# A change to a kernel

A Trainium2 kernel in Tile for eight cores. Each change is traced through the code before it is run; then its result is given, and at the end why.

## The inputs

From the reference program:

~~~python
kernel_name = 'mk_macaron_d2_jaxref_r8_ce9458'
~~~

The reference program's inputs, by name, type and shape, before any split over the cores:

~~~text
L0_attn_x: bfloat16 [2, 1024, 512]
L0_attn_w_qkv: bfloat16 [768, 512]
L0_attn_b_qkv: bfloat16 [768]
L0_attn_w_o: bfloat16 [512, 512]
L0_attn_b_o: bfloat16 [512]
L0_ffn_W: bfloat16 [512, 512]
L0_ffn_lora_A: bfloat16 [32, 512]
L0_ffn_lora_B: bfloat16 [512, 32]
L0_ffn_magnitude: bfloat16 [512]
L1_attn_w_qkv: bfloat16 [768, 512]
L1_attn_b_qkv: bfloat16 [768]
L1_attn_w_o: bfloat16 [512, 256]
L1_attn_b_o: bfloat16 [512]
L1_ffn_W_base: bfloat16 [512, 512]
L1_ffn_b_base: bfloat16 [512]
L1_ffn_W_router: bfloat16 [8, 512]
L1_ffn_lora_A: bfloat16 [8, 16, 512]
L1_ffn_lora_B: bfloat16 [8, 512, 16]
~~~

## The kernel

This version passes the check below. Parts that the changes do not touch are left out, as marked.

~~~python
import numpy as np
import ml_dtypes
import concourse.bass as bass
import concourse.tile as tile
from concourse import mybir
from concourse.libnrt import (
    PhysicalAddress,
    get_dma_mask_from_physical,
    logical_to_physical_core_id,
)
from concourse.kernels.custom_comms.operand import DstId, remote_transfer
BF = mybir.dt.bfloat16
F32 = mybir.dt.float32
U32 = mybir.dt.uint32
AF = mybir.ActivationFunctionType
ALU = mybir.AluOpType
NEG = -30000.0
SAFE = 70.0
def input_shard_spec():
    return {"L0_attn_x": ("core_a", None, None)}
def peers_of(arm):
    slot = arm.node_id_4 & 1
    rank = arm.logical % 8
    first = arm.logical - rank
    return rank, {
        r: logical_to_physical_core_id(first % 128 + r, slot, trn_type="TRN2")
        for r in range(8)
    }
# ... lines 29 to 44 left out
def split_mask(mask, n, limit=16):
    eng = [e for e in range(16) if mask >> e & 1][:limit]
    per = len(eng) // n
    return [sum(1 << e for e in eng[per * i : per * i + per]) for i in range(n)]
def constants():
# ... lines 50 to 76 left out
    parts = [swap, oneh, selk, selo, seld, np.ones((128, 128), np.float32), -np.tile(oneh, (1, 8)), blk, blk32, sel4]
# ... lines 78 to 98 left out
def kernel(tc, ins, outs):
# ... lines 100 to 108 left out
    PE, DVE, ACT, POOL = nc.tensor, nc.vector, nc.scalar, nc.gpsimd
    ET = mybir.EngineType
    sb = tc.tile_pool(name="sb", bufs=1)
    wk = tc.tile_pool(name="wk", bufs=2)
    pp = tc.tile_pool(name="pp", bufs=4)
    with sb as sb, wk as wk, pp as pp:
        def manual():
            return tc.manual_schedule(engines={ET.PE, ET.DVE, ET.Activation, ET.Pool})
        def banks():
            return tc.tile_pool(name="banks", bufs=7, space=bass.MemoryType.PSUM, reuse_waits="tile")
# ... lines 119 to 121 left out
        x0 = [sb.tile([128, 512], BF, name=f"x0_{t}") for t in range(2)]
# ... lines 123 to 127 left out
        def load(name, shape, src, eng=nc.sync, dt=BF):
            t = sb.tile(shape, dt, name=name)
            eng.dma_start(out=t[:], in_=src)
            return t
# ... lines 132 to 135 left out
        W0 = sb.tile([128, 4, 512], BF, name="W0")
# ... lines 137 to 140 left out
        Wq0 = sb.tile([128, 6, 512], BF, name="Wq0")
# ... lines 142 to 151 left out
        def row_bc(name):
            return ins[name].rearrange("(o d) -> o d", o=1).broadcast_to([128, 512])
# ... lines 154 to 159 left out
        B1 = sb.tile([128, 4, 8, 16], BF, name="B1")
# ... lines 161 to 174 left out
        ones = cst[:, 928:1056]
# ... lines 176 to 181 left out
        idle = sb.tile([128, 512], BF, name="idle")
        DVE.memset(idle[:], 0.0)
        def spin(o):
            PE.matmul(o, lhsT=idle[:, 0:128], rhs=idle[:], start=True, stop=True, skip_group_check=True)
        mhalf = sb.tile([128, 8], F32, name="mhalf")
        POOL.memset(mhalf[:], -0.5)
        warm = sb.tile([128, 1], F32, name="warm")
        ACT.activation(warm[:], mhalf[:, 0:1], AF.Exp)
        VO = sb.tile([128, 8, 8, 32], BF, name="VO")
        xall = sb.tile([128, 16, 512], BF, name="xall")
        def rstd_of(v, n=1):
            r = wk.tile([128, n], F32, name="rstd", tag="rstd", bufs=4)
            POOL.tensor_tensor(r[:], v, mhalf[:, 0:n], op=ALU.pow)
            return r
        def cp(eng, o, i, scale=None):
            if eng is ACT:
                ACT.activation(o, i, AF.Copy, scale=1.0 if scale is None else scale)
            elif scale is None:
                eng.tensor_copy(o, i)
            else:
                eng.tensor_scalar(o, i, scale, None, op0=ALU.mult)
        class X:
            def __init__(self, t, s):
                self.t, self.s = t, s
        def new_x(i):
            return X(
                [sb.tile([128, 512], F32, name=f"x{i}_{t}", tag=f"x_{t}", bufs=2) for t in range(2)],
                [sb.tile([128, 1], F32, name=f"xs{i}_{t}") for t in range(2)],
            )
        def centred(x, t):
            ns = wk.tile([128, 1], F32, name="ns", tag="ns")
            DVE.tensor_scalar(ns[:], x.s[t][:], -1.0, None, op0=ALU.mult)
            xc = wk.tile([128, 512], BF, name="xc", tag="xc")
            DVE.tensor_scalar(xc[:], x.t[t][:], 512.0, x.s[t][:], op0=ALU.mult, op1=ALU.subtract)
            q = wk.tile([128, 1], F32, name="q", tag="q")
            junk = wk.tile([128, 512], BF, name="junk", tag="junk")
            ACT.activation(junk[:], x.t[t][:], AF.Square, bias=ns[:], scale=512.0, accum_out=q[:])
            v = wk.tile([128, 1], F32, name="v", tag="v")
            POOL.tensor_scalar(v[:], q[:], 1.0 / 512.0, 1e-5 * 512.0 * 512.0, op0=ALU.mult, op1=ALU.add)
            return xc, rstd_of(v[:])
        def flipped(bank, xc, t):
            tp = bank("tp", BF)
            for k in range(4):
                PE.transpose(tp[:, 128 * k : 128 * k + 128], xc[:, 128 * k : 128 * k + 128], ident)
            xT = wk.tile([128, 4, 128], BF, name="xT", tag="xT")
            cp(DVE, xT[:], tp[:, 0:512].rearrange("p (k f) -> p k f", k=4))
            return xT
# ... lines 229 to 241 left out
        def norm_stats(x, t):
            ns = wk.tile([128, 1], F32, name="ns", tag="ns")
            DVE.tensor_scalar(ns[:], x.s[t][:], -1.0 / 512.0, None, op0=ALU.mult)
            q = wk.tile([128, 1], F32, name="q", tag="q")
            junk = wk.tile([128, 512], BF, name="junk", tag="junk")
            ACT.activation(junk[:], x.t[t][:], AF.Square, bias=ns[:], accum_out=q[:])
            v = wk.tile([128, 1], F32, name="v", tag="v")
            POOL.tensor_scalar(v[:], q[:], 1.0 / 512.0, 1e-5, op0=ALU.mult, op1=ALU.add)
            return ns, rstd_of(v[:])
        def normed_T(bank, keep, x, stats):
            hT = wk.tile([128, 4, 256], BF, name="hT", tag="hT", bufs=1)
            for t in range(2):
                h = wk.tile([128, 512], BF, name="h", tag="xc")
                DVE.tensor_scalar(h[:], x.t[t][:], stats[t][0][:], stats[t][1][:], op0=ALU.add, op1=ALU.mult)
                tp = bank("tp", BF)
                for k in range(4):
                    PE.transpose(tp[:, 128 * k : 128 * k + 128], h[:, 128 * k : 128 * k + 128], ident)
                keep(1)
                cp(ACT, hT[:, :, 128 * t : 128 * t + 128], tp[:, 0:512].rearrange("p (k f) -> p k f", k=4))
            return hT
        def proj(o, lhs, hT):
            for k in range(4):
                PE.matmul(o, lhsT=lhs(k), rhs=hT[:, k, :], start=k == 0, stop=k == 3)
        def slot(kb):
            return 2 * (kb % 4) + kb // 4
        def exchange(dst, src, pieces, stream):
            with tc.collective(replica_groups=[list(range(8))], shared_outs=[dst], sems=1, stream=stream) as cc:
                n_inc = 0
                for arm in tc.SwitchCoreId([ET.Pool], n=256):
# ... lines 271 to 289 left out
                    cc.remote_dma_fused(tr)
                cc.wait_inc(cc.sems[0], n_inc, acquire=[dst])
        with banks() as ps, manual():
            def bank(name, dt=F32):
                return ps.tile([128, 512 if dt == F32 else 1024], dt, name=name, tag="b")
            spun = ps.tile([128, 512], F32, name="spun", bufs=1)
            def keep(n):
                for _ in range(n):
                    spin(spun[:])
            keep(4)
            xin = X(x0, [sb.tile([128, 1], F32, name=f"xs0_{t}") for t in range(2)])
# ... lines 301 to 303 left out
            BT = sb.tile([32, 512], BF, name="BT")
            DVE.tensor_copy(BT[:], tp[0:32, 0:512])
            DVE.reduce_sum(xin.s[0][:], x0[0][:], axis=mybir.AxisListType.X)
            junk = wk.tile([128, 512], BF, name="junk", tag="junk")
            ACT.activation(junk[:], x0[1][:], AF.Copy, accum_out=xin.s[1][:])
            eff = sb.tile([128, 4, 512], BF, name="eff")
            ssq = sb.tile([128, 4], F32, name="ssq")
            xcs0 = []
            def eff_block(b):
                o = bank("eff")
                PE.matmul(o[:], lhsT=BT[:, 128 * b : 128 * b + 128], rhs=A0[:], start=True, stop=True)
                DVE.tensor_tensor(eff[:, b], o[:], W0[:, b], op=ALU.add)
                junk = wk.tile([128, 512], BF, name="junk", tag="junk")
                ACT.activation(junk[:], eff[:, b], AF.Square, accum_out=ssq[:, b : b + 1])
# ... lines 318 to 322 left out
            for t in range(2):
                xc0.append(wk.tile([128, 512], BF, name="xc", tag="xc"))
# ... lines 325 to 329 left out
            magT = sb.tile([128, 4], F32, name="magT")
            DVE.tensor_copy(magT[:], tpm[:, 0:4])
            r0 = []
            for t in range(2):
                q = wk.tile([128, 1], F32, name="q", tag="q")
                junk = wk.tile([128, 512], BF, name="junk", tag="junk")
                ACT.activation(junk[:], xc0[t][:], AF.Square, accum_out=q[:])
                v = wk.tile([128, 1], F32, name="v", tag="v")
# ... lines 338 to 340 left out
            WkT = sb.tile([128, 4, 3, 128], BF, name="WkT")
# ... lines 342 to 351 left out
            dg = [sb.tile([128, 128], BF, name=f"dg{b}") for b in range(4)]
            sW = sb.tile([128, 4], F32, name="sW")
# ... lines 354 to 356 left out
            WfT = sb.tile([128, 4, 512], BF, name="WfT")
# ... lines 358 to 380 left out
            WqT = sb.tile([128, 2, 4, 512], BF, name="WqT")
            def q_blocks(dst, src_of):
                v = dst.rearrange("p (h r s d) -> p h r s d", h=4, r=4, s=2)
                for blk in range(2):
                    for sw in range(2):
                        o = v[:, :, 2 * blk : 2 * blk + 2, sw, :]
                        PE.transpose(o.rearrange("p h r d -> p r h d"), src_of(blk), swap if sw else ident)
            def q_weights(gg, k2, tp, eng):
                for k in range(2):
                    q_blocks(
                        tp[:, 512 * k : 512 * k + 512],
                        lambda blk: Wq0[:, 2 * gg + blk, 256 * k2 + 128 * k : 256 * k2 + 128 * k + 128],
                    )
                cp(
                    eng,
                    WqT[:, gg, 2 * k2 : 2 * k2 + 2, :],
                    tp[:, 0:1024].rearrange("p (k f) -> p k f", k=2),
                )
# ... lines 399 to 402 left out
            bq0c = sb.tile([128, 6], BF, name="bq0c")
            DVE.tensor_copy(bq0c[:], tp[:, 0:6])
            kcol = sb.tile([128, 2], F32, name="kcol")
# ... lines 406 to 414 left out
            qrow = sb.tile([1, 1024], BF, name="qrow")
            ACT.copy(qrow[:], qtp[0:1, :])
            kn = sb.tile([128, 258], BF, name="kn")
            kt = [wk.tile([128, 256], F32, name=f"kt{a}", bufs=1) for a in range(2)]
            ksq = wk.tile([128, 256], BF, name="ksq", bufs=1)
# ... lines 420 to 428 left out
            vn = sb.tile([128, 2, 128], BF, name="vn")
            vo = bank("v")
            def v_proj(t):
                ot = vo[:, 128 * t : 128 * t + 128]
                for k in range(4):
                    PE.matmul(
                        ot,
                        lhsT=hT[:, k, 128 * t : 128 * t + 128],
                        rhs=WkT[:, k, 2, :],
                        start=k == 0 and t == 0,
                        stop=False,
                        skip_group_check=True,
                    )
                PE.matmul(ot, lhsT=ones[0:1, :], rhs=bv0[:], start=False, stop=t == 1, skip_group_check=True)
# ... lines 443 to 456 left out
            qcol = sb.tile([128, 8], F32, name="qcol")
# ... lines 458 to 468 left out
            qcs = sb.tile([128, 2], F32, name="qcs")
            DVE.tensor_scalar(qcs[:], qcol[:, 0:2], 32.0**-0.5, None, op0=ALU.mult)
            kg = sb.tile([128, 4, 258], BF, name="kg")
            exchange(kg[:], kn[:], lambda j: [(kn[:], kg[:, j])], "a")
            vg = sb.tile([128, 8, 128], BF, name="vg")
# ... lines 474 to 482 left out
            qT = sb.tile([128, 2, 4, 256], BF, name="qT")
            qok = sb.tile([128, 2, 4, 256], BF, name="qok")
            def q_proj(gg, o, h):
                proj(o, lambda k: WqT[:, gg, k, 128 * h : 128 * h + 128], hT)
                DVE.scalar_tensor_tensor(
                    qT[:, gg, h],
                    o,
                    qcol[:, 4 * gg + h : 4 * gg + h + 1],
                    tab[:, 2, :],
                    op0=ALU.add,
                    op1=ALU.mult,
                )
            flags = {}
            good = []
            def q_bound(o, qsq):
# ... lines 498 to 507 left out
                q2 = wk.tile([128, 2], F32, name="q2")
                DVE.reduce_max(q2[:], o[:, 0:16].rearrange("p (t h) -> p t h", t=2), axis=mybir.AxisListType.X)
                ok = wk.tile([128, 2], BF, name="ok")
                DVE.tensor_tensor(ok[:], q2[:], klim[:], op=ALU.is_le)
                return ok
            def safe_flag(gg, a, o, ok):
                for t in range(2):
                    PE.matmul(o, lhsT=ones, rhs=ok[:, t : t + 1], start=t == 0, stop=t == 1)
                f = sb.tile([128, 1], F32, name=f"flag{gg}{a}")
                DVE.tensor_scalar(f[:], o, 255.5, None, op0=ALU.is_ge)
                flags[gg, a] = f
            def flagged(gg, a):
                f = flags[gg, a]
                DVE.tensor_scalar(
                    qok[:, gg, 2 * a : 2 * a + 2], qT[:, gg, 2 * a : 2 * a + 2], f[:], None, op0=ALU.mult
                )
                if good:
                    g = wk.tile([1, 1], F32, name="good")
                    DVE.tensor_tensor(g[:], good[-1], f[0:1, :], op=ALU.mult)
                    good.append(g[:])
                else:
                    good.append(f[0:1, :])
            kall = sb.tile([128, 2, 1024], BF, name="kall")
            def expand(gg, c, o, eng):
                PE.matmul(
                    o[:].rearrange("p (k j m) -> p k j m", k=4, j=4),
                    lhsT=selk[:, gg, :],
                    rhs=kg[:, :, 0:256].rearrange("p j (k m) -> p k j m", k=8)[:, 4 * c : 4 * c + 4],
                    start=True,
                    stop=True,
                )
                cp(eng, kall[:, gg, 512 * c : 512 * c + 512], o[:])
            qsq0 = sb.tile([128, 2, 256], BF, name="qsq0")
# ... lines 541 to 544 left out
            k2 = wk.tile([128, 2], BF, name="k2", bufs=1)
# ... lines 546 to 556 left out
            kb8 = wk.tile([1, 8], F32, name="kb8", bufs=1)
            DVE.reduce_max(kb8[:], pk[0:1, 0:256].rearrange("p (i m) -> p i m", m=32), axis=mybir.AxisListType.X)
            expand(0, 0, bank("kx"), ACT)
            k64 = wk.tile([1, 8, 8], F32, name="k64", bufs=1)
            DVE.tensor_tensor(k64[:], prefix[:], kb8[:, None, :].broadcast_to([1, 8, 8]), op=ALU.mult)
            kpre = wk.tile([1, 8], BF, name="kpre", bufs=1)
            DVE.reduce_max(kpre[:], k64[:], axis=mybir.AxisListType.X)
            kpx = wk.tile([1, 8, 32], BF, name="kpx", bufs=1)
# ... lines 565 to 577 left out
            klim = sb.tile([128, 2], F32, name="klim")
# ... lines 579 to 583 left out
            x1b = [sb.tile([128, 512], F32, name=f"x1b_{t}", tag=f"xbb_{t}") for t in range(2)]
            for t in range(2):
                POOL.tensor_tensor(x1b[t][:], x1.t[t][:], bo0[:], op=ALU.add)
            Wop = sb.tile([128, 4, 2, 2, 4, 32], BF, name="Wop")
# ... lines 588 to 593 left out
            bbh = sb.tile([128, 512], F32, name="bbh")
            POOL.tensor_scalar(bbh[:], bb[:], 0.5, None, op0=ALU.mult)
        attnT = sb.tile([128, 4, 256], BF, name="attnT")
        WoT0 = sb.tile([128, 4, 512], BF, name="WoT0")
        WbT = sb.tile([128, 4, 512], BF, name="WbT")
        A1T = sb.tile([128, 4, 128], BF, name="A1T")
        RT = sb.tile([128, 4, 8], BF, name="RT")
        B1T = sb.tile([128, 512], BF, name="B1T")
        Wq1T = sb.tile([128, 4, 768], BF, name="Wq1T")
        Wo1T = sb.tile([128, 2, 512], BF, name="Wo1T")
        bq1c = sb.tile([128, 6], F32, name="bq1c")
        x2 = new_x(2)
        with tc.tile_pool(name="sc", bufs=3, space=bass.MemoryType.PSUM, reuse_waits="tile") as psc, tc.tile_pool(
            name="acc", bufs=1, space=bass.MemoryType.PSUM, reuse_waits="tile"
        ) as pac:
            mctx = manual()
            mctx.__enter__()
            def sc_tile():
                return psc.tile([128, 1024], F32, name="sc", tag="sc")
            def tp_tile(dt=BF):
                return pac.tile([128, 512 if dt == F32 else 1024], dt, name="tp", tag="tp")
            def prep(wt, src, nblk, ncol, scale=None):
                flat = wt[:].rearrange("p k f -> p (k f)")
                def piece(c0):
                    tp = tp_tile()
                    for c in range(8):
                        k, b = divmod(c0 + c, nblk)
                        PE.transpose(tp[:, 128 * c : 128 * c + 128], src(b, k), ident)
                    cp(DVE, flat[:, 128 * c0 : 128 * c0 + 1024], tp[:], scale)
                return [lambda c0=c0: piece(c0) for c0 in range(0, nblk * ncol, 8)]
            def col(w):
                return lambda b, k: w[:, b, 128 * k : 128 * k + 128]
            def prep_moe():
                tp = tp_tile()
                for k in range(4):
                    PE.transpose(tp[:, 128 * k : 128 * k + 128], A1[:, 128 * k : 128 * k + 128], ident)
                for b in range(4):
                    PE.transpose(
                        tp[:, 512 + 128 * b : 640 + 128 * b], B1[:, b].rearrange("p e r -> p (e r)"), ident
                    )
                DVE.tensor_copy(A1T[:], tp[:, 0:512].rearrange("p (k f) -> p k f", k=4))
                DVE.tensor_copy(B1T[:], tp[:, 512:1024])
            def prep_small():
                tp = tp_tile()
                for k in range(4):
                    PE.transpose(tp[:, 8 * k : 8 * k + 8], Rt[:, 128 * k : 128 * k + 128], ident[0:8, 0:8])
                PE.transpose(tp[:, 32:38], bq1[:], ident[0:6, 0:6])
                DVE.tensor_copy(RT[:], tp[:, 0:32].rearrange("p (k e) -> p k e", k=4))
                DVE.tensor_copy(bq1c[:], tp[:, 32:38])
            oks = {}
            def q_rest(gg, hs):
                o = tp_tile(F32)
                for n, h in enumerate(hs):
                    q_proj(gg, o[:, 256 * n : 256 * n + 256], h)
            def squares(gg, a):
                qsq = wk.tile([128, 2, 256], BF, name="qsq")
                v = qT[:, gg, 2 * a : 2 * a + 2]
                DVE.tensor_tensor(qsq[:], v, v, op=ALU.mult)
                oks[gg, a] = qsq
            def bound(gg, a):
                oks[gg, a] = q_bound(tp_tile(F32), oks[gg, a])
            def flag(gg, a):
                safe_flag(gg, a, tp_tile(F32)[:, 0:1], oks[gg, a][:])
                flagged(gg, a)
            bad = sb.tile([1, 1], mybir.dt.int32, name="bad")
            def is_bad():
                DVE.tensor_scalar(bad[:], good[-1], -1.0, 1.0, op0=ALU.mult, op1=ALU.add)
            def both(*fs):
                return lambda: [f() for f in fs]
# ... lines 663 to 695 left out
            def scores(s):
# ... lines 697 to 708 left out
                P = pp.tile([128, 4, 512], BF, name="P", tag="P")
# ... lines 710 to 717 left out
            def masked(s):
                gg, a, blocks, width = steps[s]
                for kb, o, nq in blocks:
                    v = Ps[s][:, :, o : o + 2 * nq].rearrange("p r (h n) -> p r h n", h=2)[:, :, :, 0:32]
                    DVE.tensor_tensor(v, v, mask01[:, None, None, :].broadcast_to([128, 4, 2, 32]), op=ALU.mult)
            def values(s):
                gg, a, blocks, width = steps[s]
                first = s % 5 == 0
                if first:
                    accs[gg, a] = pac.tile([128, 2, 256], F32, name="acc", tag="acc")
                acc = accs[gg, a]
                P = Ps.pop(s)
                for kb, o, nq in blocks:
                    for e in range(2):
                        for r in (0, 2, 1, 3):
                            PE.matmul(
                                acc[32 * r : 32 * r + 32, e, 32 * kb : 256],
                                lhsT=VO[:, slot(kb), 4 * gg + r, :],
                                rhs=P[:, r, o + e * nq : o + e * nq + nq],
                                start=first and e == 0,
                                stop=kb == 4 and e == 1,
                                skip_group_check=True,
                            )
            def heads_out(gg, a):
                aS = wk.tile([128, 2, 256], BF, name="aS", tag="aS")
                DVE.tensor_copy(aS[:], accs[gg, a][:])
                return aS
            def heads_last(gg, a, aS, nd):
                for part, sel in ((1, seld), (0, selo)):
                    for e in range(2):
                        PE.matmul(
                            nd[:, 256 * part : 256 * part + 256],
                            lhsT=sel[:, e, :],
                            rhs=aS[:, e, :],
                            start=part == 1 and e == 0,
                            stop=part == 0 and e == 1,
                            skip_group_check=True,
                        )
                for t in range(2):
                    rec = wk.tile([128, 128], F32, name="rec", tag="rec")
                    DVE.reciprocal(rec[:], nd[:, 256 + 128 * t : 384 + 128 * t])
                    DVE.tensor_tensor(
                        attnT[:, 2 * gg + a, 128 * t : 128 * t + 128], nd[:, 128 * t : 128 * t + 128], rec[:], op=ALU.mult
                    )
            def out_proj(op, ks):
                for t in range(2):
                    for k in ks:
                        PE.matmul(
                            op[:, 512 * t : 512 * t + 512],
                            lhsT=attnT[:, k, 128 * t : 128 * t + 128],
                            rhs=WoT0[:, k, :],
                            start=k == 0,
                            stop=k == 3,
                            skip_group_check=True,
                        )
            def heads_done(gg, a, aS, nd=None):
                nd = nd or tp_tile(F32)
                for t in range(2):
                    for e in range(2):
                        c = 256 + 8 * t + 4 * e
                        PE.matmul(
                            nd[:, c : c + 4],
                            lhsT=aS[:, e, 128 * t : 128 * t + 128],
                            rhs=sel4,
                            start=t == 0 and e == 0,
                            stop=t == 1 and e == 1,
                            skip_group_check=True,
                        )
                rec = wk.tile([128, 2, 2, 4], F32, name="rec", tag="rec0")
                DVE.reciprocal(rec[:].rearrange("p t e r -> p (t e r)"), nd[:, 256:272])
                rcx = wk.tile([128, 2, 4, 2, 16], BF, name="rcx")
                for t in range(2):
                    DVE.tensor_copy(
                        rcx[:, t], rec[:, t].rearrange("p e r -> p r e")[:, :, :, None].broadcast_to([128, 4, 2, 16])
                    )
                for t in range(2):
# ... lines 794 to 805 left out
                rex = wk.tile([128, 256], F32, name="rex")
# ... lines 807 to 809 left out
            for s in range(n_steps + 2):
                if s < n_steps:
                    scores(s)
                v = s - 2
                if pend is not None:
                    heads_done(*pend)
                    pend = None
                if extras and (v < 5 or v % 5):
                    extras.pop(0)()
                if v >= 0:
                    values(v)
# ... lines 821 to 823 left out
                if 0 <= s - 1 < n_steps:
                    masked(s - 1)
            assert not extras
            op = sc_tile()
            out_proj(op, range(3))
# ... lines 829 to 831 left out
            with tc.If(bad_v > 0, preferred_fallthrough_block=True, label="exact0"):
                for gg in range(2):
                    for a in range(2):
                        aS = wk.tile([128, 2, 256], BF, name="aS", tag="aS")
                        for e in range(2):
                            accf = tp_tile(F32)
                            for i in range(8):
                                n = 128 * (i + 1)
                                sc = sc_tile()
                                for c in range(0, n, 512):
                                    w = min(512, n - c)
                                    for r in range(4):
                                        rr = slice(32 * r, 32 * r + 32)
                                        PE.matmul(
                                            sc[rr, c : c + w],
                                            lhsT=qT[rr, gg, 2 * a + e, 32 * i : 32 * i + 32],
                                            rhs=kall[rr, gg, c : c + w],
                                            start=True,
                                            stop=False,
                                            skip_group_check=True,
                                        )
                                for r in range(4):
                                    rr = slice(32 * r, 32 * r + 32)
                                    PE.matmul(
                                        sc[rr, 128 * i : n],
                                        lhsT=oneh[rr, :],
                                        rhs=maskL[rr, :],
                                        start=False,
                                        stop=True,
                                        skip_group_check=True,
                                    )
                                nm = wk.tile([128, 1], F32, name="nm")
                                DVE.reduce_max(nm[:], sc[:, 0:n], axis=mybir.AxisListType.X)
                                DVE.tensor_scalar(nm[:], nm[:], -1.0, None, op0=ALU.mult)
                                P = pp.tile([128, 2048], BF, name="Pf", tag="P")
                                ACT.activation(P[:, 0:n], sc[:, 0:n], AF.Exp, bias=nm[:])
                                pt = psc.tile([128, 2048], BF, name="scb", tag="sc")
# ... lines 869 to 872 left out
                                PT = pp.tile([128, 2048], BF, name="PTf", tag="P")
                                DVE.tensor_copy(PT[:, 0:n], pt[:, 0:n])
                                for kb in range(i + 1):
                                    for r in range(4):
                                        PE.matmul(
                                            accf[32 * r : 32 * r + 32, 32 * i : 32 * i + 32],
                                            lhsT=VO[:, slot(kb), 4 * gg + r, :],
                                            rhs=PT[:, 128 * kb + 32 * r : 128 * kb + 32 * r + 32],
                                            start=i == 0 and kb == 0,
                                            stop=i == 7 and kb == 7,
                                            skip_group_check=True,
                                        )
# ... lines 885 to 887 left out
            with manual():
                out_proj(op, [3])
                xc2 = []
                for t in range(2):
# ... lines 892 to 894 left out
                    )
                    xc2.append(centred(x2, t))
        def moe(bank, keep, x, xcs, xn, post=None):
            T2 = range(2)
            nxt = []
            xb = [wk.tile([128, 512], F32, name="xb", tag="xb") for t in T2]
# ... lines 901 to 905 left out
            for t in T2:
                lgs.append(bank("lg")[:, 0:8])
                for k in range(4):
                    PE.matmul(lgs[t], lhsT=xTs[t][:, k, :], rhs=RT[:, k, :], start=k == 0, stop=k == 3)
                hAs.append(bank("hA")[:, 0:128])
                for k in range(4):
                    PE.matmul(hAs[t], lhsT=A1T[:, k, :], rhs=xTs[t][:, k, :], start=k == 0, stop=k == 3)
            def tiles(name, shape, dt=F32):
                return [wk.tile(shape, dt, name=name, tag=name) for t in T2]
# ... lines 915 to 928 left out
            for t in T2:
                DVE.max(m8[t][:], lgs[t])
                DVE.tensor_tensor(d2[t][:], m8[t][:, 1:2], m8[t][:, 0:1], op=ALU.subtract)
                DVE.max_index(i8[t][:], m8[t][:], lgs[t])
# ... lines 933 to 937 left out
                DVE.scalar_tensor_tensor(w8[t][:], oh[t][:, 1], e2[t][:], oh[t][:, 0], op0=ALU.mult, op1=ALU.add)
                DVE.reciprocal(s1[t][:], s1[t][:])
                DVE.tensor_scalar(
                    w[t][:], w8[t][:, :, None].broadcast_to([128, 8, 16]), s1[t][:], None, op0=ALU.mult
                )
            for t in T2:
                ys.append(bank("y"))
                for k in range(4):
                    PE.matmul(ys[t][:], lhsT=xTs[t][:, k, :], rhs=WbT[:, k, :], start=k == 0, stop=False)
# ... lines 947 to 951 left out
            for t in T2:
                PE.matmul(ys[t][:], lhsT=u[t][:], rhs=B1T[:], start=False, stop=True)
                if xn.s is None:
                    DVE.scalar_tensor_tensor(xn.t[t], ys[t][:], xcs[t][1][:], xb[t][:], op0=ALU.mult, op1=ALU.add)
                else:
                    DVE.scalar_tensor_tensor(
                        xn.t[t][:], ys[t][:], xcs[t][1][:], xb[t][:], op0=ALU.mult, op1=ALU.add, accum_out=xn.s[t][:]
                    )
                    nxt.append(post(xn, t))
            return nxt
        with banks() as ps, manual():
            def bank(name, dt=F32):
                return ps.tile([128, 512 if dt == F32 else 1024], dt, name=name, tag="b")
            spun = ps.tile([128, 512], F32, name="spun", bufs=1)
            def keep(n):
                for _ in range(n):
                    spin(spun[:])
# ... lines 969 to 974 left out
            k1n = sb.tile([128, 2, 256], BF, name="k1n")
# ... lines 976 to 979 left out
            v1n = sb.tile([128, 2, 256], BF, name="v1n")
            o = bank("v1")
            for t in range(2):
                ot = o[:, 256 * t : 256 * t + 256]
                for k in range(4):
                    PE.matmul(
                        ot,
                        lhsT=h1T[:, k, 128 * t : 128 * t + 128],
                        rhs=Wq1T[:, k, 512:768],
                        start=k == 0 and t == 0,
                        stop=False,
                        skip_group_check=True,
                    )
                PE.matmul(ot, lhsT=ones[0:1, :], rhs=bv1[:], start=False, stop=t == 1, skip_group_check=True)
            ACT.copy(v1n[:], o[:].rearrange("p (t f) -> p t f", t=2))
            k1g = sb.tile([128, 4, 2, 256], BF, name="k1g")
            exchange(k1g[:], k1n[:], lambda j: [(k1n[:], k1g[:, j])], "c")
            V1 = sb.tile([128, 8, 256], BF, name="V1")
            exchange(
                V1[:],
                v1n[:],
                lambda j: [
                    (v1n[32 * i : 32 * i + 32], V1[32 * j : 32 * j + 32, 2 * i : 2 * i + 2]) for i in range(4)
                ],
                "d",
            )
            q1T = sb.tile([128, 2, 256], BF, name="q1T")
            for b in range(2):
                o = bank("q1")
                proj(o[:, 0:256], lambda k: Wq1T[:, k, 128 * b : 128 + 128 * b], h1T)
                DVE.tensor_scalar(q1T[:, b], o[:, 0:256], bq1c[:, b : b + 1], None, op0=ALU.add)
            keep(4)
            x4b = [sb.tile([128, 512], F32, name=f"x4b_{t}", tag=f"xbb_{t}") for t in range(2)]
            for t in range(2):
                POOL.tensor_tensor(x4b[t][:], x4.t[t][:], bo1[:], op=ALU.add)
            kall1 = sb.tile([128, 2, 1024], BF, name="kall1")
            for hh in range(2):
                DVE.tensor_copy(
                    kall1[:, hh].rearrange("p (k j m) -> p j k m", k=8, j=4),
                    k1g[:, :, hh].rearrange("p j (k m) -> p j k m", k=8),
                )
        attn1T = sb.tile([128, 2, 256], BF, name="attn1T")
        mx = sb.tile([128, 2, 8, 2], F32, name="mx")
        mxc = sb.tile([128, 2, 8], F32, name="mxc")
        sd = sb.tile([128, 2, 256], BF, name="sd")
        x5 = new_x(5)
        with tc.tile_pool(name="sc1", bufs=1, space=bass.MemoryType.PSUM, reuse_waits="tile") as psc, manual():
            def row_max(hh, i, c):
                sc = psc.tile([128, 512], F32, name="smax", tag="smax", bufs=2)
                n = min(512, 128 * (i + 1) - 512 * c)
                diag = 128 * i - 512 * c
                for r in range(4):
                    PE.matmul(
                        sc[32 * r : 32 * r + 32, 0:n],
                        lhsT=q1T[32 * r : 32 * r + 32, hh, 32 * i : 32 * i + 32],
                        rhs=kall1[32 * r : 32 * r + 32, hh, 512 * c : 512 * c + n],
                        start=True,
                        stop=diag >= 512,
                        skip_group_check=True,
                    )
                for r in range(4) if diag < 512 else ():
                    PE.matmul(
                        sc[32 * r : 32 * r + 32, diag : diag + 128],
# ... lines 1043 to 1047 left out
                    )
                o = mx[:, hh, i, c : c + 1] if i >= 4 else mxc[:, hh, i : i + 1]
                DVE.reduce_max(o, sc[:, 0:n], axis=mybir.AxisListType.X)
            def shifts(hh, kbs):
                lo, hi = kbs[-1], kbs[0] + 1
                if hi > 4:
                    l4 = max(lo, 4)
                    DVE.tensor_tensor(mxc[:, hh, l4:hi], mx[:, hh, l4:hi, 0], mx[:, hh, l4:hi, 1], op=ALU.max)
                DVE.tensor_tensor(
                    sd[:, hh].rearrange("p (i m) -> p i m", i=8)[:, lo:hi],
                    negh[:, lo:hi],
                    mxc[:, hh, lo:hi, None].broadcast_to([128, hi - lo, 32]),
                    op=ALU.mult,
                )
            acc = psc.tile([128, 512], F32, name="acc", tag="acc")
            den = psc.tile([128, 512], F32, name="den", tag="den")
            def scores1(hh, kbs):
                o, blocks = 0, []
                for kb in kbs:
                    nq = 256 - 32 * kb
                    blocks.append((kb, o, nq))
                    o += nq
                width = o
                scs = psc.tile([128, 4, 512], F32, name="sc", tag="sc")
                for kb, o, nq in blocks:
                    for what in range(3):
                        for r in range(4):
                            rr = slice(32 * r, 32 * r + 32)
                            if what == 0:
                                l, q, w = kall1[rr, hh, 128 * kb : 128 * kb + 128], q1T[rr, hh, 32 * kb : 256], nq
                            elif what == 1:
                                l, q, w = ones[rr, 0:128], sd[rr, hh, 32 * kb : 256], nq
                            else:
                                l, q, w = maskL[rr, :], oneh[rr, :], 32
                            PE.matmul(
                                scs[:, r, o : o + w],
                                lhsT=l,
                                rhs=q,
                                start=what == 0,
                                stop=what == 2,
                                skip_group_check=True,
                            )
                P = pp.tile([128, 4, 512], BF, name="P1", tag="P")
                for rp in range(2):
                    ACT.activation(
                        P[:, 2 * rp : 2 * rp + 2, 0:width], scs[:, 2 * rp : 2 * rp + 2, 0:width], AF.Exp
                    )
                return P, blocks
            def values1(hh, P, blocks):
                for kb, o, nq in blocks:
                    for dst in (acc, den):
                        for r in range(4):
                            dd = 128 * hh + 32 * r
                            PE.matmul(
                                dst[32 * r : 32 * r + 32, 256 * hh + 32 * kb : 256 * hh + 256],
                                lhsT=V1[:, slot(kb), dd : dd + 32] if dst is acc else ones[:, 0:32],
                                rhs=P[:, r, o : o + nq],
                                start=hh == 0 and kb == 7,
                                stop=hh == 1 and kb == 0,
                                skip_group_check=True,
                            )
            def normalise(hh, t):
                c = slice(256 * hh + 128 * t, 256 * hh + 128 * t + 128)
                rec = wk.tile([128, 128], F32, name="rec1", tag="rec")
                DVE.reciprocal(rec[:], den[:, c])
                DVE.tensor_tensor(attn1T[:, hh, 128 * t : 128 * t + 128], acc[:, c], rec[:], op=ALU.mult)
            groups = ([7, 6, 5], [4, 3, 2], [1, 0])
            maxima = []
            for hh in range(2):
                for kbs in groups:
                    for i in kbs:
                        for c in range(i // 4 + 1):
                            last = i == kbs[-1] and c == i // 4
                            maxima.append((hh, i, c, kbs if last else None))
            def next_max(n):
                for _ in range(n):
                    hh, i, c, last = maxima.pop(0)
                    row_max(hh, i, c)
                    if last is not None:
                        shifts(hh, last)
            got = {}
            plan = [
                (8, None, (0, 0)),
                (3, (0, 0), (0, 1)),
                (3, (0, 1), (0, 2)),
                (4, (0, 2), None),
                (2, None, (1, 0)),
                (3, (1, 0), (1, 1)),
                (1, (1, 1), (1, 2)),
            ]
            for n, v, s in plan:
                next_max(n)
                if v is not None:
                    values1(v[0], *got.pop(v))
                if s is not None:
                    got[s] = scores1(s[0], groups[s[1]])
            assert not maxima
            for t in range(2):
                normalise(0, t)
            values1(1, *got.pop((1, 2)))
            ops = [psc.tile([128, 512], F32, name="op", tag="smax", bufs=2) for t in range(2)]
            xc5 = []
            for t in range(2):
                PE.matmul(
                    ops[t][:], lhsT=attn1T[:, 0, 128 * t : 128 * t + 128], rhs=Wo1T[:, 0, :], start=True, stop=False
                )
            for t in range(2):
                normalise(1, t)
            for t in range(2):
                PE.matmul(
                    ops[t][:], lhsT=attn1T[:, 1, 128 * t : 128 * t + 128], rhs=Wo1T[:, 1, :], start=False, stop=True
                )
                DVE.scalar_tensor_tensor(
                    x5.t[t][:], ops[t][:], 1.0, x4b[t][:],
                    op0=ALU.mult, op1=ALU.add, accum_out=x5.s[t][:],
                )
                xc5.append(centred(x5, t))
        with banks() as ps, manual():
            def bank(name, dt=F32):
                return ps.tile([128, 512 if dt == F32 else 1024], dt, name=name, tag="b")
            spun = ps.tile([128, 512], F32, name="spun", bufs=1)
            def keep(n):
                for _ in range(n):
                    spin(spun[:])
            x6 = [sb.tile([128, 512], BF, name=f"x6_{t}") for t in range(2)]
            every = [xall[:, 8 * t : 8 * t + 8, :] for t in range(2)]
            def send():
                with tc.collective(
                    replica_groups=[list(range(8))], shared_outs=[xall[:]], sems=2, stream="e"
                ) as cc:
                    for t in range(2):
# ... lines 1179 to 1194 left out
~~~

## The check

Each version is built for the chip and then run in the instruction-level simulator with its race detector on. The run must end, and the outputs must be finite and agree with the reference within bounds. A version can fail by a data race, a semaphore race, a deadlock, NaN or inf, wrong values, a read of memory that it has not written, or a refusal by the build. The simulator fills memory that was never written with NaN and refuses most reads of bytes that still belong to an earlier tile. Tile gives a tile its slot at its first write; tiles of one tag take their slots in the order in which the code first writes them, while other ready work may be reordered; a deadlock over slots is found when the kernel is built.

## Change 1, to the kernel above

~~~diff
--- before.py
+++ after.py
@@ -1059,8 +1059,7 @@
                     mxc[:, hh, lo:hi, None].broadcast_to([128, hi - lo, 32]),
                     op=ALU.mult,
                 )
-            acc = psc.tile([128, 512], F32, name="acc", tag="acc")
-            den = psc.tile([128, 512], F32, name="den", tag="den")
+            accs1 = {}
             def scores1(hh, kbs):
                 o, blocks = 0, []
                 for kb in kbs:
@@ -1094,24 +1093,26 @@
                     )
                 return P, blocks
             def values1(hh, P, blocks):
+                if hh not in accs1:
+                    accs1[hh] = psc.tile([128, 2, 256], F32, name="acc", tag="acc", bufs=2)
                 for kb, o, nq in blocks:
-                    for dst in (acc, den):
+                    for part in range(2):
                         for r in range(4):
                             dd = 128 * hh + 32 * r
                             PE.matmul(
-                                dst[32 * r : 32 * r + 32, 256 * hh + 32 * kb : 256 * hh + 256],
-                                lhsT=V1[:, slot(kb), dd : dd + 32] if dst is acc else ones[:, 0:32],
+                                accs1[hh][32 * r : 32 * r + 32, part, 32 * kb : 256],
+                                lhsT=ones[:, 0:32] if part else V1[:, slot(kb), dd : dd + 32],
                                 rhs=P[:, r, o : o + nq],
-                                start=hh == 0 and kb == 7,
-                                stop=hh == 1 and kb == 0,
+                                start=kb == 1 and part == 0,
+                                stop=kb == 5 and part == 1,
                                 skip_group_check=True,
                             )
             def normalise(hh, t):
-                c = slice(256 * hh + 128 * t, 256 * hh + 128 * t + 128)
+                c = slice(128 * t, 128 * t + 128)
                 rec = wk.tile([128, 128], F32, name="rec1", tag="rec")
-                DVE.reciprocal(rec[:], den[:, c])
-                DVE.tensor_tensor(attn1T[:, hh, 128 * t : 128 * t + 128], acc[:, c], rec[:], op=ALU.mult)
-            groups = ([7, 6, 5], [4, 3, 2], [1, 0])
+                DVE.reciprocal(rec[:], accs1[hh][:, 1, c])
+                DVE.tensor_tensor(attn1T[:, hh, c], accs1[hh][:, 0, c], rec[:], op=ALU.mult)
+            groups = ([1, 0], [4, 3, 2], [7, 6, 5])
             maxima = []
             for hh in range(2):
                 for kbs in groups:
@@ -1127,32 +1128,38 @@
                         shifts(hh, last)
             got = {}
             plan = [
-                (8, None, (0, 0)),
-                (3, (0, 0), (0, 1)),
-                (3, (0, 1), (0, 2)),
-                (4, (0, 2), None),
-                (2, None, (1, 0)),
-                (3, (1, 0), (1, 1)),
-                (1, (1, 1), (1, 2)),
+                (4, "S", 0, 0),
+                (2, "V", 0, 0),
+                (1, "S", 0, 1),
+                (2, "V", 0, 1),
+                (4, "S", 0, 2),
+                (2, "V", 0, 2),
+                (1, "S", 1, 0),
+                (3, "N", 0, 0),
+                (0, "V", 1, 0),
+                (0, "S", 1, 1),
+                (2, "N", 0, 1),
+                (0, "V", 1, 1),
+                (3, "S", 1, 2),
+                (0, "N", 1, 0),
+                (0, "V", 1, 2),
             ]
-            for n, v, s in plan:
+            for n, what, hh, g in plan:
                 next_max(n)
-                if v is not None:
-                    values1(v[0], *got.pop(v))
-                if s is not None:
-                    got[s] = scores1(s[0], groups[s[1]])
-            assert not maxima
-            for t in range(2):
-                normalise(0, t)
-            values1(1, *got.pop((1, 2)))
+                if what == "S":
+                    got[hh, g] = scores1(hh, groups[g])
+                elif what == "V":
+                    values1(hh, *got.pop((hh, g)))
+                else:
+                    normalise(hh, g)
+            assert not maxima and not got
             ops = [psc.tile([128, 512], F32, name="op", tag="smax", bufs=2) for t in range(2)]
             xc5 = []
             for t in range(2):
                 PE.matmul(
                     ops[t][:], lhsT=attn1T[:, 0, 128 * t : 128 * t + 128], rhs=Wo1T[:, 0, :], start=True, stop=False
                 )
-            for t in range(2):
-                normalise(1, t)
+            normalise(1, 1)
             for t in range(2):
                 PE.matmul(
                     ops[t][:], lhsT=attn1T[:, 1, 128 * t : 128 * t + 128], rhs=Wo1T[:, 1, :], start=False, stop=True
~~~

### Trace

1. The hunks, in order.
 - Hunk 1 drops the two `psc` tiles `acc` and `den` (one PSUM bank each) and adds the dict `accs1`.
 - Hunk 2, `values1`: allocates `[128, 2, 256]` F32 per `hh` under tag "acc" with `bufs=2`. Part 0 holds values and part 1 the denominator. New `start` is `kb == 1 and part == 0`; new `stop` is `kb == 5 and part == 1`.
 - Hunk 2, `normalise`: reads `accs1[hh][:, 1, c]` and `[:, 0, c]`, with c = 128t..128t+128.
 - Hunk 2, `groups`: becomes `([1, 0], [4, 3, 2], [7, 6, 5])`, which also reorders `maxima` and the `shifts` calls.
 - Hunk 3, `plan`: 15 entries of S, V and N; `normalise(0, 0)`, `(0, 1)` and `(1, 0)` move into it, and `normalise(1, 1)` stays behind the first output matmuls.

2. PSUM space. One accumulator is 2·256·4 = 2048 bytes, so one bank, and two buffers make 2 banks. "smax" takes 2 banks and "sc" `[128, 4, 512]` takes 4. The total is 8 of 8, as before with acc 1 + den 1. The "op" tiles share tag "smax". Space closes.

3. Do the flags work with two parts in one bank? The first block of `hh` is kb=1, part 0. For r = 0..3 each matmul writes quadrant r, columns 32..255, with start, and clears the bits of the bank in that quadrant. Part 1 of kb=1 writes columns 288..511 without start: bits clear, so it overwrites. Then kb=0, part 0 writes 0..255: columns 0..31 have clear bits and are overwritten, the others add. Part 1 behaves the same. No later block has kb=1, so no second clear occurs. The Trainium skill's PSUM page allows exactly this: `first_mm` once per bank and quadrant, later groups on disjoint columns. The last block is kb=5, part 1, where stop sits. Flags close.

4. Is `normalise(1, 0)` too early, before `V (1, 2)`? It reads query columns 0..127. Group 2 writes from 32·5 = 160 at the lowest, and group 1 includes kb=4, which starts at 128. After groups 0 and 1, columns 0..127 are final. The DVE read and the later PE writes touch one bank; Tile orders accesses of two engines to one bank of a tensor, and the PSUM page permits a synchronised read of a partial sum. `normalise(0, 0)` and `(0, 1)` come after `V (0, 2)`. Their values are complete.

5. P and score widths. `[1, 0]` gives kb=1: o=0, nq=224; kb=0: o=224, nq=256; width 480. `[4, 3, 2]` gives 128+160+192 = 480. `[7, 6, 5]` gives 32+64+96 = 192. All fit 512. The `got` keys match every V with an earlier S: (0,0), (0,1), (0,2), (1,0), (1,1), (1,2). Only one or two P tiles live at a time, within `bufs=4`.

6. The `maxima` list by hand. For one `hh`: i=1 c0; i=0 c0 (last, `shifts` of [1,0]); i=4 c0, c1; i=3 c0; i=2 c0 (last); i=7 c0, c1; i=6 c0, c1; i=5 c0, c1 (last). That is 2+4+6 = 12, so 24 in all. The plan sums 4+2+1+2+4+2+1+3+0+0+2+0+3+0+0 = 24. The assert holds.

7. Which columns of `sd` exist at the first scores? `next_max(4)` pops i=1, i=0, i=4 c0 and i=4 c1. Only the second has `last` set, so one call runs: `shifts(0, [1, 0])` with `lo, hi = kbs[-1], kbs[0] + 1` = 0, 2. It writes `sd[:, hh].rearrange("p (i m) -> p i m", i=8)[:, lo:hi]`, that is columns 0..63 of hh=0.

8. What does `scores1(0, [1, 0])` read? For what == 1 the line is `ones[rr, 0:128], sd[rr, hh, 32 * kb : 256], nq`. With kb=1 it reads columns 32..255, and with kb=0 columns 0..255. Is the index of `sd` perhaps the key block, so that 0..63 would be enough? The rhs beside it at what == 0 is `q1T[rr, hh, 32 * kb : 256]`, and the row maxima come from queries `q1T[..., 32 * i : 32 * i + 32]`. So `sd` is indexed by query block, and key block kb needs the shifts of every i ≥ kb.

9. Under the old order [7,6,5] first, kb=5 needed i=5..7, all written by the 6 maxima before it; kb=2 then needed i=2..7, also done. The old descent supplied every suffix. Under the new ascent kb=1 needs i=1..7 and only i=0 and 1 are there. Columns 64..255 of hh=0 are missing.

10. Does anything else write them? `sd = sb.tile([128, 2, 256], BF, name="sd")` is created just before this pool, with its own name and no memset printed. The only printed writer is `shifts`. The omitted lines 1043 to 1047 finish the arguments of the mask matmul in `row_max`. The next write, `shifts(0, [4, 3, 2])`, comes at the sixth maximum, in the plan entry after these matmuls. Tile keeps program order between a read and a later write of those bytes, so that write cannot come forward to fill them. No schedule cures it.

11. A middle trip and a late one. S(0,1) runs at 7 maxima: i=0..4 are shifted, yet kb=4 reads columns 128..255, of which 160..255 are missing. S(0,2) runs at 16 maxima, after all 12 of hh=0, and is complete. For hh=1, S(1,0) comes at 4+2+1+2+4+2+1 = 16, again with only i=0,1 of hh=1 shifted. The fault repeats.

12. Consequence. The PE takes never-written `sd` bytes as its moving operand on the first scores; the simulator holds NaN there. Multiplied by ones and summed, they would spoil `scs`, then P through Exp, then the accumulators. The primary event is the read of unwritten SBUF; the NaN is what it carries.

13. Remaining places. `ops` and the final `normalise(1, 1)` follow `V (1, 2)`. `attn1T[:, 0, ...]` is fully written before the first output matmuls, and `attn1T[:, 1, 0:128]` is written by N(1,0). The reciprocal's PSUM source is legal for DVE, and the multiply has one PSUM tensor plus SBUF `rec`. These close.

14. Weighing. One certain fault stands on every schedule: `scores1(0, [1, 0])` reads `sd` columns 64..255 before any write. Flags, banks and counts are sound. The forecast is a read of memory never written, with NaN as the near alternative label for the same event.

Verdict before the run: it reads memory that it has not written, or goes out of bounds (chance of passing: 3 in 100).

### Result

The version read memory that it had not written, or went out of bounds.

~~~text
concourse.bass_interp.WorkerFailure: Worker process crashed during simulation: 3 (exit code 1), 5 (exit code 1), 6 (exit code 1), 7 (exit code 1), 8 (exit code 1)
Worker 3 raised RuntimeError: Attempt to read data for sbuf tensor sd_5469 (id: 470) accessed memory that's partially uninitialized
(The other workers' errors are in this exception's `raised`, and on stderr.)
~~~

## Trying a fix

Steps 7 to 9 and 11 found this fault. The message's `sd_5469` is `sd`, reported by worker 3. Key block 0 needs the shifts of i=0..7, so all 12 maxima of a head must precede its S entry for `[1, 0]`; the plan counts must supply that for both heads.

~~~diff
--- before.py
+++ after.py
@@ -1129,5 +1129,5 @@
             got = {}
             plan = [
-                (4, "S", 0, 0),
+                (12, "S", 0, 0),
                 (2, "V", 0, 0),
                 (1, "S", 0, 1),
@@ -1136,10 +1136,10 @@
                 (2, "V", 0, 2),
                 (1, "S", 1, 0),
-                (3, "N", 0, 0),
+                (0, "N", 0, 0),
                 (0, "V", 1, 0),
                 (0, "S", 1, 1),
-                (2, "N", 0, 1),
+                (0, "N", 0, 1),
                 (0, "V", 1, 1),
-                (3, "S", 1, 2),
+                (0, "S", 1, 2),
                 (0, "N", 1, 0),
                 (0, "V", 1, 2),
~~~

Twelve maxima precede S(0,0), and 2+1+2+4+2+1 = 12 more are finished by S(1,0). The sum is 24, so the assert holds, and every `sd` column is written before its first read. Ascending groups and early `normalise` calls stay. PSUM stays at 8 banks, and no slot is added. The remaining risk is a hidden fault in the shared accumulator bank, read at `normalise(1, 0)` before its stop; the old kernel also read its accumulators before stop. Chance of passing: 93 in 100.

The patched version passed the check.

The run confirms that the counts 12, 0, 0 and 0 close the fault for both heads, and that the flags and the early `normalise` pass with them. It was not run on a chip. The patch cures the fault. It gives up the start of a head's scores after part of its maxima: all 24 now precede S(1,0), where the change had 16. The four counts were not tested separately.

## Why change 1 failed

A matmul's read of a slice as `rhs` needs every column of it written earlier in program order. The rule comes from the message and the code's indexing. In the passing kernel `groups = ([7, 6, 5], [4, 3, 2], [1, 0])` wrote each suffix before its first reader. A chip would be harmed: a query could get whatever the memory held as its shifts in some key blocks and true ones in others, and the quotient of values and denominator does not cancel that.

The trace in hindsight. Steps 7 to 9 decided it: one `shifts` call before a read that needs query blocks up to 7.

Step 11 is false in "S(0,2) runs at 16 maxima": 4+2+1+2+4 = 13. Its conclusion holds, because 13 covers the 12 of hh=0; 16 is the count at S(1,0).

Step 10 rested partly on left-out lines for the claim that nothing else writes `sd`. The message settles that doubt, at least for part of the tensor. The flags and the early `normalise` of steps 3 and 4 were first run to the end in the patched version, which leaves the flags and the order of the plan entries as they were, changes only the counts, and passes. No second fault showed.

To carry over. When a change alters the order in which blocks are produced or consumed, compare the range each consumer reads with the range its producer has written by that point in the plan. A slice that runs to the end of a buffer needs the whole suffix, not just the block named by its index.
